# Self-attention phase: earlier slots for the projection, transpose and layer-norm jobs, and a smaller set of waits on the tensor engine ahead of the P·V products

A Trainium2 kernel in raw Bass, reviewed for correctness before it was run.

## The reference

~~~python
import numpy as np
import jax
import jax.numpy as jnp
def _softmax(x, axis=-1):
    return jax.nn.softmax(x, axis=axis)
def _gelu(x):
    return jax.nn.gelu(x, approximate=True)
def _silu(x):
    return jax.nn.silu(x)
def _sigmoid(x):
    return jax.nn.sigmoid(x)
def _layernorm(x, axis=-1, eps=1e-05):
    m = jnp.mean(x, axis=axis, keepdims=True)
    v = jnp.var(x, axis=axis, keepdims=True)
    return (x - m) / jnp.sqrt(v + eps)
def _scatter_add(tgt, idx, src, axis=0):
    return tgt.at[idx].add(src)
def _segment_sum(src, seg, n):
    return jax.ops.segment_sum(src, seg, n)
kernel_name = 'mk_xattn_seq_d2_seqx_r2_fe99fa'
def setup_inputs(seed: int=0):
    np.random.seed(seed)
    _w = jnp.asarray
    def _rec_inputs():
        import jax
        import jax.numpy as jnp
        _rk = jax.random.key(seed)
        x = -0.0002928 + 1 * jax.random.normal(jax.random.fold_in(_rk, 1), (8, 512, 512), jnp.float32)
        _lenS = 512 - jax.random.randint(jax.random.fold_in(_rk, 7), (8,), 0, max(1, 512 // 4) + 1, jnp.int32)
        _lenS2 = 77 - jax.random.randint(jax.random.fold_in(_rk, 8), (8,), 0, max(1, 77 // 4) + 1, jnp.int32)
        _ctx_768P = jax.random.normal(jax.random.fold_in(_rk, 11), (8, 16, 384), jnp.float32)
        _ctx_768c = jax.random.dirichlet(jax.random.fold_in(_rk, 511), 0.3 * jnp.ones((16,), jnp.float32), (8, 77))
        _ctx_768t = jnp.einsum('bsk,bkd->bsd', _ctx_768c, _ctx_768P)
        _ctx_768t = _ctx_768t * jax.lax.rsqrt(jnp.mean(jnp.square(_ctx_768t)) + 1e-12) * 0.953939
        ctx_768 = 2.09791e-05 + 1.00001 * (_ctx_768t + 0.3 * jax.random.normal(jax.random.fold_in(_rk, 611), (8, 77, 384), jnp.float32))
        return (x, ctx_768)
    x, ctx_768 = _rec_inputs()
    def _L0_xattn_setup():
        import jax, jax.numpy as jnp
        import numpy as np
        DIM1, DIM2, H = (512, 384, 16)
        HID = 4 * DIM1
        EPS = 1e-05
        def layernorm(x, w, b):
            mu = jnp.mean(x, axis=-1, keepdims=True)
            var = jnp.mean((x - mu) ** 2, axis=-1, keepdims=True)
            return (x - mu) * jax.lax.rsqrt(var + EPS) * w + b
        key = jax.random.key(seed)
        ks = jax.random.split(key, 12)
        s1 = 1.0 / np.sqrt(DIM1)
        s2 = 1.0 / np.sqrt(DIM2)
        sh = 1.0 / np.sqrt(HID)
        return {'x': jax.random.normal(ks[0], (4, 512, DIM1), jnp.float32), 'y': jax.random.normal(ks[1], (4, 512, DIM2), jnp.float32), 'ln1_w': jnp.ones((DIM1,), jnp.float32), 'ln1_b': jnp.zeros((DIM1,), jnp.float32), 'ln2_w': jnp.ones((DIM2,), jnp.float32), 'ln2_b': jnp.zeros((DIM2,), jnp.float32), 'ln3_w': jnp.ones((DIM1,), jnp.float32), 'ln3_b': jnp.zeros((DIM1,), jnp.float32), 'Wq': jax.random.uniform(ks[2], (DIM1, DIM1), jnp.float32, -s1, s1), 'Wkv': jax.random.uniform(ks[3], (DIM2, 2 * DIM1), jnp.float32, -s2, s2), 'Wproj': jax.random.uniform(ks[4], (DIM1, DIM1), jnp.float32, -s1, s1), 'bproj': jnp.zeros((DIM1,), jnp.float32), 'W1': jax.random.uniform(ks[5], (DIM1, HID), jnp.float32, -s1, s1), 'b1': jnp.zeros((HID,), jnp.float32), 'W2': jax.random.uniform(ks[6], (HID, DIM1), jnp.float32, -sh, sh), 'b2': jnp.zeros((DIM1,), jnp.float32)}
    _L0_xattn_all = _L0_xattn_setup()
    _L0_xattn_in = {k: v for k, v in _L0_xattn_all.items() if k in ('ln1_w', 'ln1_b', 'ln2_w', 'ln2_b', 'ln3_w', 'ln3_b', 'Wq', 'Wkv', 'Wproj', 'bproj', 'W1', 'b1', 'W2', 'b2')}
    del _L0_xattn_all
    def _L1_xattn_setup():
        import jax, jax.numpy as jnp
        import numpy as np
        B, S, L = (2, 1024, 256)
        WIDTH, HEADS, CTX = (512, 16, 384)
        HD = WIDTH // HEADS
        EPS = 1e-05
        def _layernorm(x, g, b):
            m = jnp.mean(x, axis=-1, keepdims=True)
            v = jnp.mean(jnp.square(x - m), axis=-1, keepdims=True)
            return (x - m) * jax.lax.rsqrt(v + EPS) * g + b
        def _mha(q_in, kv_in, wq, bq, wk, bk, wv, bv, wo, bo):
            b = q_in.shape[0]
            q = (q_in @ wq.T + bq).reshape(b, -1, HEADS, HD).transpose(0, 2, 1, 3)
            k = (kv_in @ wk.T + bk).reshape(b, -1, HEADS, HD).transpose(0, 2, 1, 3)
            v = (kv_in @ wv.T + bv).reshape(b, -1, HEADS, HD).transpose(0, 2, 1, 3)
            scores = jnp.einsum('bhqd,bhkd->bhqk', q, k) * HD ** (-0.5)
            p = jax.nn.softmax(scores, axis=-1)
            o = jnp.einsum('bhqk,bhkd->bhqd', p, v)
            o = o.transpose(0, 2, 1, 3).reshape(b, -1, WIDTH)
            return o @ wo.T + bo
        key = jax.random.key(seed)
        ks = jax.random.split(key, 32)
        def xav(k, shape, gain=1.0):
            fan_out, fan_in = shape
            a = gain * np.sqrt(6.0 / (fan_in + fan_out))
            return jax.random.uniform(k, shape, jnp.float32, -a, a)
        g2 = 1.0 / np.sqrt(2.0)
        inp = {'x': jax.random.normal(ks[0], (B, S, WIDTH), jnp.float32), 'context': jax.random.normal(ks[1], (B, L, CTX), jnp.float32), 'ln1_g': jnp.ones((WIDTH,), jnp.float32), 'ln1_b': jnp.zeros((WIDTH,), jnp.float32), 'ln2_g': jnp.ones((WIDTH,), jnp.float32), 'ln2_b': jnp.zeros((WIDTH,), jnp.float32), 'ln3_g': jnp.ones((WIDTH,), jnp.float32), 'ln3_b': jnp.zeros((WIDTH,), jnp.float32), 'sa_wq': xav(ks[2], (WIDTH, WIDTH), g2), 'sa_bq': jnp.zeros((WIDTH,), jnp.float32), 'sa_wk': xav(ks[3], (WIDTH, WIDTH), g2), 'sa_bk': jnp.zeros((WIDTH,), jnp.float32), 'sa_wv': xav(ks[4], (WIDTH, WIDTH), g2), 'sa_bv': jnp.zeros((WIDTH,), jnp.float32), 'sa_wo': xav(ks[5], (WIDTH, WIDTH), 1.0), 'sa_bo': jnp.zeros((WIDTH,), jnp.float32), 'ca_wq': xav(ks[6], (WIDTH, WIDTH), g2), 'ca_bq': jnp.zeros((WIDTH,), jnp.float32), 'ca_wk': xav(ks[7], (WIDTH, CTX), g2), 'ca_bk': jnp.zeros((WIDTH,), jnp.float32), 'ca_wv': xav(ks[8], (WIDTH, CTX), g2), 'ca_bv': jnp.zeros((WIDTH,), jnp.float32), 'ca_wo': xav(ks[9], (WIDTH, WIDTH), 1.0), 'ca_bo': jnp.zeros((WIDTH,), jnp.float32), 'mlp_w1': 0.02 * jax.random.normal(ks[10], (4 * WIDTH, WIDTH), jnp.float32), 'mlp_b1': jnp.zeros((4 * WIDTH,), jnp.float32), 'mlp_w2': 0.02 * jax.random.normal(ks[11], (WIDTH, 4 * WIDTH), jnp.float32), 'mlp_b2': jnp.zeros((WIDTH,), jnp.float32)}
        return inp
    _L1_xattn_all = _L1_xattn_setup()
    _L1_xattn_in = {k: v for k, v in _L1_xattn_all.items() if k in ('ln1_g', 'ln1_b', 'ln2_g', 'ln2_b', 'ln3_g', 'ln3_b', 'sa_wq', 'sa_bq', 'sa_wk', 'sa_bk', 'sa_wv', 'sa_bv', 'sa_wo', 'sa_bo', 'ca_wq', 'ca_bq', 'ca_wk', 'ca_bk', 'ca_wv', 'ca_bv', 'ca_wo', 'ca_bo', 'mlp_w1', 'mlp_b1', 'mlp_w2', 'mlp_b2')}
    del _L1_xattn_all
    return {'x': x, 'ctx_768': ctx_768, 'L0_xattn_ln1_w': _L0_xattn_in['ln1_w'], 'L0_xattn_ln1_b': _L0_xattn_in['ln1_b'], 'L0_xattn_ln2_w': _L0_xattn_in['ln2_w'], 'L0_xattn_ln2_b': _L0_xattn_in['ln2_b'], 'L0_xattn_ln3_w': _L0_xattn_in['ln3_w'], 'L0_xattn_ln3_b': _L0_xattn_in['ln3_b'], 'L0_xattn_Wq': _L0_xattn_in['Wq'], 'L0_xattn_Wkv': _L0_xattn_in['Wkv'], 'L0_xattn_Wproj': _L0_xattn_in['Wproj'], 'L0_xattn_bproj': _L0_xattn_in['bproj'], 'L0_xattn_W1': _L0_xattn_in['W1'], 'L0_xattn_b1': _L0_xattn_in['b1'], 'L0_xattn_W2': _L0_xattn_in['W2'], 'L0_xattn_b2': _L0_xattn_in['b2'], 'L1_xattn_ln1_g': _L1_xattn_in['ln1_g'], 'L1_xattn_ln1_b': _L1_xattn_in['ln1_b'], 'L1_xattn_ln2_g': _L1_xattn_in['ln2_g'], 'L1_xattn_ln2_b': _L1_xattn_in['ln2_b'], 'L1_xattn_ln3_g': _L1_xattn_in['ln3_g'], 'L1_xattn_ln3_b': _L1_xattn_in['ln3_b'], 'L1_xattn_sa_wq': _L1_xattn_in['sa_wq'], 'L1_xattn_sa_bq': _L1_xattn_in['sa_bq'], 'L1_xattn_sa_wk': _L1_xattn_in['sa_wk'], 'L1_xattn_sa_bk': _L1_xattn_in['sa_bk'], 'L1_xattn_sa_wv': _L1_xattn_in['sa_wv'], 'L1_xattn_sa_bv': _L1_xattn_in['sa_bv'], 'L1_xattn_sa_wo': _L1_xattn_in['sa_wo'], 'L1_xattn_sa_bo': _L1_xattn_in['sa_bo'], 'L1_xattn_ca_wq': _L1_xattn_in['ca_wq'], 'L1_xattn_ca_bq': _L1_xattn_in['ca_bq'], 'L1_xattn_ca_wk': _L1_xattn_in['ca_wk'], 'L1_xattn_ca_bk': _L1_xattn_in['ca_bk'], 'L1_xattn_ca_wv': _L1_xattn_in['ca_wv'], 'L1_xattn_ca_bv': _L1_xattn_in['ca_bv'], 'L1_xattn_ca_wo': _L1_xattn_in['ca_wo'], 'L1_xattn_ca_bo': _L1_xattn_in['ca_bo'], 'L1_xattn_mlp_w1': _L1_xattn_in['mlp_w1'], 'L1_xattn_mlp_b1': _L1_xattn_in['mlp_b1'], 'L1_xattn_mlp_w2': _L1_xattn_in['mlp_w2'], 'L1_xattn_mlp_b2': _L1_xattn_in['mlp_b2']}
def reference(x, ctx_768, L0_xattn_ln1_w, L0_xattn_ln1_b, L0_xattn_ln2_w, L0_xattn_ln2_b, L0_xattn_ln3_w, L0_xattn_ln3_b, L0_xattn_Wq, L0_xattn_Wkv, L0_xattn_Wproj, L0_xattn_bproj, L0_xattn_W1, L0_xattn_b1, L0_xattn_W2, L0_xattn_b2, L1_xattn_ln1_g, L1_xattn_ln1_b, L1_xattn_ln2_g, L1_xattn_ln2_b, L1_xattn_ln3_g, L1_xattn_ln3_b, L1_xattn_sa_wq, L1_xattn_sa_bq, L1_xattn_sa_wk, L1_xattn_sa_bk, L1_xattn_sa_wv, L1_xattn_sa_bv, L1_xattn_sa_wo, L1_xattn_sa_bo, L1_xattn_ca_wq, L1_xattn_ca_bq, L1_xattn_ca_wk, L1_xattn_ca_bk, L1_xattn_ca_wv, L1_xattn_ca_bv, L1_xattn_ca_wo, L1_xattn_ca_bo, L1_xattn_mlp_w1, L1_xattn_mlp_b1, L1_xattn_mlp_w2, L1_xattn_mlp_b2):
    import jax
    import jax.numpy as jnp
    def _L0_xattn_ref(x, y, ln1_w, ln1_b, ln2_w, ln2_b, ln3_w, ln3_b, Wq, Wkv, Wproj, bproj, W1, b1, W2, b2):
        import jax, jax.numpy as jnp
        import numpy as np
        DIM1, DIM2, H = (512, 384, 16)
        HID = 4 * DIM1
        EPS = 1e-05
        def layernorm(x, w, b):
            mu = jnp.mean(x, axis=-1, keepdims=True)
            var = jnp.mean((x - mu) ** 2, axis=-1, keepdims=True)
            return (x - mu) * jax.lax.rsqrt(var + EPS) * w + b
        B, N1, C1 = x.shape
        hd = C1 // H
        scale = hd ** (-0.5)
        xn = layernorm(x, ln1_w, ln1_b)
        yn = layernorm(y, ln2_w, ln2_b)
        q = (xn @ Wq).reshape(B, N1, H, hd).transpose(0, 2, 1, 3)
        kv = (yn @ Wkv).reshape(B, y.shape[1], 2, H, hd)
        k = kv[:, :, 0].transpose(0, 2, 1, 3)
        v = kv[:, :, 1].transpose(0, 2, 1, 3)
        attn = jax.nn.softmax(jnp.einsum('bhqd,bhkd->bhqk', q, k) * scale, axis=-1)
        o = jnp.einsum('bhqk,bhkd->bhqd', attn, v).transpose(0, 2, 1, 3).reshape(B, N1, C1)
        x = x + (o @ Wproj + bproj)
        h = jax.nn.gelu(layernorm(x, ln3_w, ln3_b) @ W1 + b1, approximate=False)
        x = x + (h @ W2 + b2)
        return x
    def _L1_xattn_ref(x, context, ln1_g, ln1_b, ln2_g, ln2_b, ln3_g, ln3_b, sa_wq, sa_bq, sa_wk, sa_bk, sa_wv, sa_bv, sa_wo, sa_bo, ca_wq, ca_bq, ca_wk, ca_bk, ca_wv, ca_bv, ca_wo, ca_bo, mlp_w1, mlp_b1, mlp_w2, mlp_b2):
        import jax, jax.numpy as jnp
        import numpy as np
        B, S, L = (2, 1024, 256)
        WIDTH, HEADS, CTX = (512, 16, 384)
        HD = WIDTH // HEADS
        EPS = 1e-05
        def _layernorm(x, g, b):
            m = jnp.mean(x, axis=-1, keepdims=True)
            v = jnp.mean(jnp.square(x - m), axis=-1, keepdims=True)
            return (x - m) * jax.lax.rsqrt(v + EPS) * g + b
        def _mha(q_in, kv_in, wq, bq, wk, bk, wv, bv, wo, bo):
            b = q_in.shape[0]
            q = (q_in @ wq.T + bq).reshape(b, -1, HEADS, HD).transpose(0, 2, 1, 3)
            k = (kv_in @ wk.T + bk).reshape(b, -1, HEADS, HD).transpose(0, 2, 1, 3)
            v = (kv_in @ wv.T + bv).reshape(b, -1, HEADS, HD).transpose(0, 2, 1, 3)
            scores = jnp.einsum('bhqd,bhkd->bhqk', q, k) * HD ** (-0.5)
            p = jax.nn.softmax(scores, axis=-1)
            o = jnp.einsum('bhqk,bhkd->bhqd', p, v)
            o = o.transpose(0, 2, 1, 3).reshape(b, -1, WIDTH)
            return o @ wo.T + bo
        h = _layernorm(x, ln1_g, ln1_b)
        x = x + _mha(h, h, sa_wq, sa_bq, sa_wk, sa_bk, sa_wv, sa_bv, sa_wo, sa_bo)
        h = _layernorm(x, ln2_g, ln2_b)
        x = x + _mha(h, context, ca_wq, ca_bq, ca_wk, ca_bk, ca_wv, ca_bv, ca_wo, ca_bo)
        h = _layernorm(x, ln3_g, ln3_b)
        h = jax.nn.gelu(h @ mlp_w1.T + mlp_b1, approximate=False) @ mlp_w2.T + mlp_b2
        return x + h
    x = _L0_xattn_ref(x, ctx_768, L0_xattn_ln1_w, L0_xattn_ln1_b, L0_xattn_ln2_w, L0_xattn_ln2_b, L0_xattn_ln3_w, L0_xattn_ln3_b, L0_xattn_Wq, L0_xattn_Wkv, L0_xattn_Wproj, L0_xattn_bproj, L0_xattn_W1, L0_xattn_b1, L0_xattn_W2, L0_xattn_b2)
    x = _L1_xattn_ref(x, ctx_768, L1_xattn_ln1_g, L1_xattn_ln1_b, L1_xattn_ln2_g, L1_xattn_ln2_b, L1_xattn_ln3_g, L1_xattn_ln3_b, L1_xattn_sa_wq, L1_xattn_sa_bq, L1_xattn_sa_wk, L1_xattn_sa_bk, L1_xattn_sa_wv, L1_xattn_sa_bv, L1_xattn_sa_wo, L1_xattn_sa_bo, L1_xattn_ca_wq, L1_xattn_ca_bq, L1_xattn_ca_wk, L1_xattn_ca_bk, L1_xattn_ca_wv, L1_xattn_ca_bv, L1_xattn_ca_wo, L1_xattn_ca_bo, L1_xattn_mlp_w1, L1_xattn_mlp_b1, L1_xattn_mlp_w2, L1_xattn_mlp_b2)
    return x
_drawn_inputs = setup_inputs
def setup_inputs(seed=0):
    import zlib
    import numpy as np
    out = dict(_drawn_inputs(seed))
    spreads = {'L0_xattn_ln1_w': (1.0, 0.6),
     'L0_xattn_ln1_b': (0.0, 0.8),
     'L0_xattn_ln2_w': (1.0, 0.2),
     'L0_xattn_ln2_b': (0.0, 0.1),
     'L0_xattn_ln3_w': (1.0, 0.2),
     'L0_xattn_ln3_b': (0.0, 0.367),
     'L0_xattn_bproj': (0.0, 0.1),
     'L0_xattn_b1': (0.0, 0.1),
     'L0_xattn_b2': (0.0, 0.1),
     'L1_xattn_ln1_g': (1.0, 0.2),
     'L1_xattn_ln1_b': (0.0, 0.1),
     'L1_xattn_ln2_g': (1.0, 0.6),
     'L1_xattn_ln2_b': (0.0, 0.8),
     'L1_xattn_ln3_g': (1.0, 0.2),
     'L1_xattn_ln3_b': (0.0, 0.431),
     'L1_xattn_sa_bq': (0.0, 2.0),
     'L1_xattn_sa_bk': (0.0, 2.0),
     'L1_xattn_sa_bv': (0.0, 0.1),
     'L1_xattn_sa_bo': (0.0, 0.1),
     'L1_xattn_ca_bq': (0.0, 0.8),
     'L1_xattn_ca_bk': (0.0, 2.0),
     'L1_xattn_ca_bv': (0.0, 0.1),
     'L1_xattn_ca_bo': (0.0, 0.1),
     'L1_xattn_mlp_b1': (0.0, 0.1),
     'L1_xattn_mlp_b2': (0.0, 0.1)}
    factors = {'L0_xattn_Wq': 2.895}
    for name, (base, spread) in spreads.items():
        noise = np.random.default_rng([zlib.crc32(name.encode()), seed]).standard_normal(out[name].shape)
        drawn = base * np.exp(spread * noise) if base else spread * noise
        out[name] = jnp.asarray(drawn.astype(out[name].dtype))
    for name, factor in factors.items():
        out[name] = (out[name] * factor).astype(out[name].dtype)
    return out
~~~

## The kernel before

This version passed the check below.

Parts that the change does not touch are left out, as marked.

~~~python
from contextlib import ExitStack
import numpy as np
import concourse.bass as bass
from concourse import mybir
F32 = mybir.dt.float32
F32R = mybir.dt.float32r
ACT = mybir.ActivationFunctionType
ALU = mybir.AluOpType
AX = mybir.AxisListType
P = 128
B, S, D = 8, 512, 512
L, CTX = 77, 384
H, HD = 16, 32
HID = 4 * D
KT = D // P
CT = CTX // P
TT = S // P
G = H // 4
JT = HID // P
GL = 4 * L
SCALE = HD ** -0.5
EPS = 1e-5
COLS = [("L0_ln1_w", D), ("L0_ln1_b", D), ("L0_ln2_w", CTX), ("L0_ln2_b", CTX), ("L0_ln3_w", D), ("L0_ln3_b", D),
# ... lines 24 to 26 left out
COL_AT, NCOL = {}, 0
# ... lines 28 to 46 left out
class Phase:
# ... lines 48 to 54 left out
    def sb(self, name, shape, dt=F32):
        return self.ctx.enter_context(self.nc.sbuf_tensor(f"{self.name}_{name}", shape, dt))
    def banks(self, name, n):
        return [self.ctx.enter_context(self.nc.psum_tensor(f"{self.name}_{name}{i}", [P, 512], F32)) for i in range(n)]
    def events(self, name, per=1, unit=1):
        self.sems.append(self.nc.alloc_semaphore(f"{self.name}_{name}"))
# ... lines 61 to 193 left out
def feed_forward(nc, name, cst, x_in, x_out, ln_w, ln_b, w1, b1, w2, b2_row):
    with ExitStack() as ctx:
# ... lines 196 to 213 left out
        FIRST = 4
# ... lines 215 to 323 left out
        def _(dve):
# ... lines 325 to 327 left out
            def weights_lo(i):
                wt.hi.wait(dve, i, 0)
                wt.lo.up(weight_lo(nc, wt, i))
            def stat(n, t):
                x.full[t].wait(dve, n, 0 if static(n, 0) else -1)
                x.e_st.up(ln_stats(nc, x, t))
            def aggregate(n):
                for t in range(TT):
                    x.e_st.wait(dve, n, t, ph.passed)
                    x.e_mv.up(ln_mean(nc, x, t))
            def normalise(n):
                x.e_rs.wait(dve, n, 0)
                for t in range(TT):
# ... lines 341 to 344 left out
            def pro():
                cst.wait_cols(dve)
                for t in range(TT):
                    stat(0, t)
                aggregate(0)
                normalise(0)
                weights_lo(0)
                for c in range(KT):
# ... lines 353 to 355 left out
            def body(b, par, last):
                for j in range(1, JT):
# ... lines 358 to 360 left out
                    if not last:
                        if 1 <= j < 5:
                            stat(b + 1, j - 1)
                        if j == 5:
                            aggregate(b + 1)
                        if j == 6:
                            normalise(b + 1)
                        if 8 <= j < 12:
                            hi(b + 1, j - 8, 1 - par)
# ... lines 370 to 373 left out
                    e_acc.wait(dve, b, t)
                    x.e_res.up(add_out(nc, x, acc[t], t))
            pairs(dve, pro, body)
        @block.gpsimd
        def _(pool):
            def layer_norm(n, par):
                x.e_mv.wait(pool, n, TT - 1, ph.passed)
                x.e_ve.up(ln_eps(nc, x))
                x.e_power.wait(pool, 0, 0)
                x.e_ve.wait(pool, n, 0)
                x.e_rs.up(ln_rsqrt(nc, x))
                for c in range(KT):
                    x.e_hh.wait(pool, n, c)
                    x.e_hl.up(ln_lo(nc, x, c, par))
            def pro():
                x.e_power.up(ln_power(nc, x))
                layer_norm(0, 0)
            def body(b, par, last):
                if not last:
                    layer_norm(b + 1, 1 - par)
                if static(b, 0):
                    x.bias_in.wait(pool, 0, 0)
                for t in range(TT):
                    x.full[t].wait(pool, b, 1 if last else 2)
                    x.e_xb.up(add_bias(nc, x, t))
            pairs(pool, pro, body)
def self_attention(nc, name, cst, x_in, x_out, ln_w, ln_b, wq, bq, wk, bk, wv, bv, wo, bo_row):
    with ExitStack() as ctx:
        ph = Phase(nc, ctx, name)
        W = {n: (ph.sb(f"{n}h", [P, KT, D], F32R), ph.sb(f"{n}l", [P, KT, D], F32R)) for n in ("wq", "wk", "wv", "wo")}
        stack = {n: ph.sb(f"stack_{n}", [P, 2, 4, S], F32R) for n in "qk"}
        parts = {n: ph.sb(f"parts_{n}", [P, 2, S], F32R) for n in "qk"}
        Vh, Vl = (ph.sb(n, [P, TT, D], F32R) for n in ("Vh", "Vl"))
        Vbh, Vbl = (ph.sb(n, [P, TT, 4, P], F32R) for n in ("Vbh", "Vbl"))
        Pr = ph.sb("Pr", [P, 2, TT, S])
        PTh, PTl = (ph.sb(n, [P, 2, S], F32R) for n in ("PTh", "PTl"))
        nmax, rsum, rinv = (ph.sb(n, [P, 2, TT]) for n in ("nmax", "rsum", "rinv"))
        bqs = ph.sb("bqs", [P, KT])
        oTh, oTl = ph.sb("oTh", [P, G, S], F32R), ph.sb("oTl", [P, G, S], F32R)
        x = token_buffers(ph, ln_w, ln_b, temps=1)
        x_old, x_new = token_tiles(x_in), token_tiles(x_out)
        wt = weight_staging(ph, [flat(Pr[:, i // 2, 2 * (i % 2):2 * (i % 2) + 2, :]) for i in range(4)])
        for n, w, scale in (("wq", wq, SCALE), ("wk", wk, 1.0), ("wv", wv, 1.0), ("wo", wo, 1.0)):
            add_matrix(wt, w, *W[n], scale)
        QK_CHUNKS, V_CHUNKS, CHUNKS = 4, 6, 8
        TILES = H * TT
        pj, s_bank, t_bank, o_bank = ph.banks("pj", 2), ph.banks("s", 3), ph.banks("t", 2), ph.banks("o", 1)[0]
        e_zero = ph.events("v_zero", 2)
        e_bqs = ph.events("bqs_set")
        e_v = ph.events("v", TT)
        e_vh, e_vl = ph.events("vh", TT), ph.events("vl", TT)
        e_vb = ph.events("vb", 2 * H)
        e_qk = ph.events("qk", 2 * G)
        e_qkh, e_qkl = ph.events("qkh", 2 * G), ph.events("qkl", 2 * G)
        e_stack = ph.events("stack", 2 * G, 16 * 8)
        e_s = ph.events("s", TILES)
        e_mx = ph.events("mx", TILES)
        e_ex = ph.events("ex", TILES)
        e_ri = ph.events("ri", TILES)
        e_pn = ph.events("pn", TILES)
        e_tp = ph.events("tp", TILES)
        e_ph, e_pl = ph.events("ph", TILES), ph.events("pl", TILES)
        e_pv = ph.events("pv", TILES)
        e_oh, e_ol = ph.events("oh", G), ph.events("ol", G)
        e_out = ph.events("out", TT)
        LEAD, LAG, S_BANKS = 6, 2, 3
        def s_before(s):
            return s - S_BANKS if s >= S_BANKS else (-1, -3, -2)[s]
        JOBS = {2: ("qk", 0, 1, 0), 4: ("qk", 0, 1, 1),
                7: ("O", -1, 0), 9: ("O", -1, 1), 12: ("O", -1, 2), 14: ("O", -1, 3),
                18: ("qk", 0, 2, 0), 21: ("qk", 0, 2, 1), 29: ("qk", 0, 3, 0), 34: ("qk", 0, 3, 1),
                36: ("T", 1, 0), 38: ("T", 1, 1), 40: ("T", 1, 2), 42: ("T", 1, 3),
                44: ("qk", 1, 0, 0), 46: ("qk", 1, 0, 1),
                51: ("V", 1, 0), 53: ("V", 1, 1), 56: ("V", 1, 2), 58: ("V", 1, 3)}
        def jobs(b, v, actions):
            if v in JOBS:
                kind, ahead, *which = JOBS[v]
                if exists(b + ahead):
                    actions[kind](b + ahead, *which)
        def tile(b, s):
            return (b, s) if s < TILES else (b + 1, s - TILES)
        block = ctx.enter_context(nc.Block())
        @block.sync
        def _(sp):
            def stacks(b, g):
                for i, n in enumerate("qk"):
                    e_qkl.wait(sp, b, 2 * g + i, ph.passed)
                    e_s.wait(sp, b, 4 * (g - 1) * TT - 1, ph.passed)
                    for j in range(4):
                        src = f32(parts[n][32 * j:32 * j + 32, :, :])
                        for half in range(2):
                            rows = src if n == "k" else src[:, half:half + 1, :].broadcast_to([HD, 2, S])
                            sp.dma_start(f32(stack[n][64 * half:64 * half + 64, g % 2, j, :]), rows)\
                              .then_inc(e_stack.sem, 16)
            def store(b):
                for t in range(TT):
                    x.e_res.wait(sp, b, t, ph.passed)
                    x.stored[t].up(sp.dma_start(x_new[b, t], x.xs[:, t, :]))
            def pro():
                for t in range(TT):
                    x.full[t].up(sp.dma_start(x.xs[:, t, :], x_old[0, t]))
                load_weights(sp, wt, 0, CHUNKS)
                x.bias_in.up(sp.dma_start(x.bias[:, :], bo_row.partition_broadcast(P)))
                stacks(0, 0)
            def body(b, last):
                stacks(b, 1)
                if static(b, 0):
                    x.e_tr.wait(sp, 0, KT - 1)
                else:
                    store(b - 1)
                if not last:
                    for t in range(TT):
                        x.stored[t].wait(sp, b - 1, 0, ph.passed)
                        x.full[t].up(sp.dma_start(x.xs[:, t, :], x_old[b + 1, t]))
                stacks(b, 2)
                stacks(b, 3)
                if last:
                    for t in range(TT):
                        x.stored[t].wait(sp, b - 1, 0)
                        x.full[t].up(sp.dma_start(x.xs[:, t, :], x_old[b, t]))
                    store(b)
                else:
                    x.e_tr.wait(sp, b + 1, KT - 1, ph.passed)
                    for t in range(TT):
                        x.full[t].up(sp.dma_start(x.xs[:, t, :], x_old[b, t]))
                    stacks(b + 1, 0)
            run(sp, pro, body)
            for t in range(TT):
                x.stored[t].wait(sp, B - 1, 0)
        @block.tensor
        def _(pe):
            def T(n, c):
                x.e_xn.wait(pe, n, TT - 1)
                if c < 2:
                    e_qkl.wait(pe, n, c - 2)
                else:
                    x.e_hf.wait(pe, n, c - 2)
                x.e_tr.up(ln_transpose(nc, x, pj[c % 2], c, cst.ident[:, :]))
            def qk(b, g, i):
                if g == 0:
                    x.e_hl.wait(pe, b, KT - 1)
                elif g == 1:
                    e_vl.wait(pe, b, 2 + i)
                elif g == 2 and not static(b, 0):
                    x.e_res.wait(pe, b - 1, 2 + i)
                else:
                    e_qkl.wait(pe, b, 2 * (g - 1) + i)
                wh, wl = W["w" + "qk"[i]]
                gs = slice(g * P, (g + 1) * P)
                for c in range(KT):
                    last = product(nc, pj[i][:, :], wh[:, c, gs], wl[:, c, gs], x.hTh[:, 0, c, :],
                                   x.hTl[:, 0, c, :], c == 0, c == KT - 1)
                e_qk.up(last)
            def V(b, t):
                if static(b, 0):
                    wt.lo.wait(pe, V_CHUNKS - 1, 0)
                if t < 2:
                    e_qkl.wait(pe, b, t)
                else:
                    e_vl.wait(pe, b, t - 2)
                ts = slice(t * P, (t + 1) * P)
                wh, wl = W["wv"]
                for c in range(KT):
                    last = product(nc, pj[t % 2][:, :], x.hTh[:, 0, c, ts], x.hTl[:, 0, c, ts], wh[:, c, :],
                                   wl[:, c, :], c == 0, c == KT - 1)
                e_v.up(last)
            def scores(b, s):
                h, qt = s // TT, s % TT
                g, j = h // 4, h % 4
                if qt == 0 and j == 0:
                    e_stack.wait(pe, b, 2 * g + 1)
                e_ex.wait(pe, b, s_before(s))
                e_s.up(nc.tensor.matmul(s_bank[s % S_BANKS][:, :], stack["q"][:, g % 2, j, qt * P:(qt + 1) * P],
                                        stack["k"][:, g % 2, j, :], start=True, stop=True))
            def P_transposed(b, v):
                h, pair, kp = v // 4, v // 2 % 2, v % 2
                if kp == 0:
                    e_pn.wait(pe, b, v + 1)
                e_pl.wait(pe, b, v - 2)
                for k in range(2):
                    for q in range(2):
                        kt, qt = 2 * kp + k, 2 * pair + q
                        last = nc.tensor.transpose(t_bank[v % 2][:, (2 * k + q) * P:(2 * k + q + 1) * P],
                                                   Pr[:, h % 2, qt, kt * P:(kt + 1) * P], cst.ident[:, :])
                e_tp.up(last)
            def PV(b, v):
                h, pair, kp = v // 4, v // 2 % 2, v % 2
                g, j = h // 4, h % 4
                if v % 4 == 0:
                    e_vb.wait(pe, b, 2 * h + 1)
                if v % 16 == 0:
                    e_ol.wait(pe, b, g - 1)
                e_pl.wait(pe, b, v)
                for k in range(2):
                    kt, cols = 2 * kp + k, slice(2 * k * P, 2 * (k + 1) * P)
                    last = product(nc, o_bank[:, 2 * pair * P:2 * (pair + 1) * P], Vbh[:, kt, j, :], Vbl[:, kt, j, :],
                                   PTh[:, v % 2, cols], PTl[:, v % 2, cols], v % 16 == 0 and k == 0,
                                   v % 16 == 15 and k == 1)
                e_pv.up(last)
            def O(b, t, last=False):
                if t == 0:
                    e_ol.wait(pe, b, G - 1)
                if t >= 2:
                    x.e_res.wait(pe, b, t - 2)
                elif last:
                    e_qkl.wait(pe, b, 6 + t)
                else:
                    e_qkl.wait(pe, b + 1, 2 + t)
                ts = slice(t * P, (t + 1) * P)
                wh, wl = W["wo"]
                for g in range(G):
                    m = product(nc, pj[t % 2][:, :], oTh[:, g, ts], oTl[:, g, ts], wh[:, g, :], wl[:, g, :],
                                g == 0, g == G - 1)
                e_out.up(m)
            def pro():
                cst.wait_ident(pe)
                for c in range(KT):
                    T(0, c)
                wt.lo.wait(pe, QK_CHUNKS - 1, 0)
                for i in range(2):
                    qk(0, 0, i)
                for t in range(TT):
                    V(0, t)
                for s in range(LEAD):
                    scores(0, s)
                wt.lo.wait(pe, CHUNKS - 1, 0)
            def body(b, last):
                for v in range(TILES):
                    jobs(b, v, {"qk": qk, "O": O, "T": T, "V": V})
                    if not (last and v + LEAD >= TILES):
                        scores(*tile(b, v + LEAD))
                    P_transposed(b, v)
                    if v >= LAG:
                        PV(b, v - LAG)
                    elif not static(b, 0):
                        PV(b - 1, v - LAG + TILES)
                if last:
                    for v in range(TILES - LAG, TILES):
                        PV(b, v)
                    for t in range(TT):
                        O(b, t, last=True)
            run(pe, pro, body)
        @block.scalar
        def _(act):
            def qk_hi(b, g, i):
                e_qk.wait(act, b, 2 * g + i)
                e_stack.wait(act, b, 2 * (g - 1) + i)
                e_qkh.up(add_hi(nc, parts["qk"[i]][:, 0, :], pj[i][:, :], (bqs if i == 0 else bk)[:, g:g + 1]))
            def v_hi(b, t):
                e_v.wait(act, b, t)
                e_vb.wait(act, b, -1)
                e_vh.up(add_hi(nc, Vh[:, t, :], pj[t % 2][:, :], None))
            def exp(b, s):
                h, qt = s // TT, s % TT
                e_mx.wait(act, b, s)
                e_tp.wait(act, b, (s - 8) // 2 * 2 + 1)
                e_ex.up(nc.scalar.activation(Pr[:, h % 2, qt, :], s_bank[s % S_BANKS][:, :], ACT.Exp,
                                             bias=nmax[:, h % 2, qt:qt + 1], accum_out=rsum[:, h % 2, qt:qt + 1]))
            def p_hi(b, v):
                e_tp.wait(act, b, v)
                e_pv.wait(act, b, v - 2)
                e_ph.up(add_hi(nc, PTh[:, v % 2, :], t_bank[v % 2][:, :], None))
            def o_hi(b, g):
                e_pv.wait(act, b, (4 * g + 4) * TT - 1)
                e_out.wait(act, b, -1)
                e_oh.up(add_hi(nc, oTh[:, g, :], o_bank[:, :], bv[:, g:g + 1]))
            def whole(n, c):
                x.e_tr.wait(act, n, c)
                x.e_hl.wait(act, n, c - x.temps)
                x.e_hf.up(ln_whole(nc, x, pj[c % 2], c))
            def weights_hi(first, end):
                for i in range(first, end):
                    wt.full[i % wt.ns].wait(act, i // wt.ns, 0)
                    wt.hi.up(weight_hi(nc, wt, i))
            def pro():
                cst.wait_cols(act)
                weights_hi(0, QK_CHUNKS)
                for c in range(KT):
                    whole(0, c)
                e_bqs.wait(act, 0, 0)
                for i in range(2):
                    qk_hi(0, 0, i)
                weights_hi(QK_CHUNKS, CHUNKS)
                for t in range(TT):
                    v_hi(0, t)
                for s in range(LEAD):
                    exp(0, s)
            def body(b, last):
                for v in range(TILES):
                    if v == LAG and not static(b, 0):
                        o_hi(b - 1, G - 1)
                    elif v % 16 == LAG and v > LAG:
                        o_hi(b, v // 16 - 1)
                    jobs(b, v, {"qk": qk_hi, "O": lambda n, t: None, "T": whole, "V": v_hi})
                    p_hi(b, v)
                    if not (last and v + LEAD >= TILES):
                        exp(*tile(b, v + LEAD))
                if last:
                    o_hi(b, G - 1)
            run(act, pro, body)
        @block.vector
        def _(dve):
            def qk_lo(b, g, i):
                e_qkh.wait(dve, b, 2 * g + i)
                n = "qk"[i]
                e_qkl.up(add_lo(nc, parts[n][:, 1, :], parts[n][:, 0, :], pj[i][:, :],
                                (bqs if i == 0 else bk)[:, g:g + 1]))
            def v_lo(b, t):
                e_vh.wait(dve, b, t)
                e_vl.up(add_lo(nc, Vl[:, t, :], Vh[:, t, :], pj[t % 2][:, :], None))
            def maximum(b, s):
                h, qt = s // TT, s % TT
                e_s.wait(dve, b, s)
                e_mx.up(nc.vector.reduce_max(nmax[:, h % 2, qt:qt + 1], s_bank[s % S_BANKS][:, :], AX.X, negate=True))
            def inverse(b, s):
                h, qt = s // TT, s % TT
                e_ex.wait(dve, b, s)
                e_ri.up(nc.vector.reciprocal(rinv[:, h % 2, qt:qt + 1], rsum[:, h % 2, qt:qt + 1]))
            def p_lo(b, v):
                e_ph.wait(dve, b, v)
                e_pl.up(add_lo(nc, PTl[:, v % 2, :], PTh[:, v % 2, :], t_bank[v % 2][:, :], None))
            def o_lo(b, g):
                e_oh.wait(dve, b, g)
                e_ol.up(add_lo(nc, oTl[:, g, :], oTh[:, g, :], o_bank[:, :], bv[:, g:g + 1]))
            def stat(n, t):
                x.full[t].wait(dve, n, 0 if static(n, 0) else -1)
                x.e_st.up(ln_stats(nc, x, t))
            def aggregate(n):
                for t in range(TT):
                    x.e_st.wait(dve, n, t, ph.passed)
                    x.e_mv.up(ln_mean(nc, x, t))
            def normalise(n, t):
                x.e_rs.wait(dve, n, 0)
                x.e_xn.up(ln_normalise(nc, x, t))
            def hi(n, c):
                x.e_hf.wait(dve, n, c)
                x.e_hh.up(ln_hi(nc, x, c))
            def weights_lo(first, end):
                for i in range(first, end):
                    wt.hi.wait(dve, i, 0)
                    wt.lo.up(weight_lo(nc, wt, i))
            def add_output(b, t):
                x.e_xb.wait(dve, b, t)
                e_out.wait(dve, b, t)
                x.e_res.up(add_out(nc, x, pj[t % 2], t))
            def pro():
                cst.wait_cols(dve)
                e_bqs.up(nc.vector.tensor_scalar(bqs[:, :], bq, SCALE, None, ALU.mult))
                for t in range(TT):
                    stat(0, t)
                aggregate(0)
                for t in range(TT):
                    normalise(0, t)
                weights_lo(0, QK_CHUNKS)
                for c in range(KT):
                    hi(0, c)
                e_bqs.wait(dve, 0, 0)
                for i in range(2):
                    qk_lo(0, 0, i)
                weights_lo(QK_CHUNKS, CHUNKS)
                for t in range(TT):
                    v_lo(0, t)
                for s in range(LEAD):
                    maximum(0, s)
                    if s:
                        inverse(0, s - 1)
            def body(b, last):
                for v in range(TILES):
                    if v == LAG and not static(b, 0):
                        o_lo(b - 1, G - 1)
                    elif v % 16 == LAG and v > LAG:
                        o_lo(b, v // 16 - 1)
                    jobs(b, v, {"qk": qk_lo, "O": add_output, "T": hi, "V": v_lo})
                    if not (last and v + LEAD >= TILES):
                        maximum(*tile(b, v + LEAD))
                    p_lo(b, v)
                    if not (last and v + LEAD - 1 >= TILES):
                        inverse(*tile(b, v + LEAD - 1))
                    if not last:
                        if 22 <= v < 26:
                            stat(b + 1, v - 22)
                        if v == 26:
                            aggregate(b + 1)
                        if 28 <= v < 32:
                            normalise(b + 1, v - 28)
                if last:
                    o_lo(b, G - 1)
                    for t in range(TT):
                        add_output(b, t)
            run(dve, pro, body)
        @block.gpsimd
        def _(pool):
            def normal(b, s):
                h, qt = s // TT, s % TT
                e_ri.wait(pool, b, s, ph.passed)
                p = Pr[:, h % 2, qt, :]
                e_pn.up(nc.gpsimd.tensor_scalar(p, p, rinv[:, h % 2, qt:qt + 1], 0.0, ALU.mult, ALU.add))
            def place_v(b, h):
                j = h % 4
                e_pv.wait(pool, b, (h - 4) * TT + TT - 1, ph.passed)
                if h == 0:
                    e_vl.wait(pool, b, TT - 1, ph.passed)
                for dst, src in ((Vbh, Vh), (Vbl, Vl)):
                    e_vb.up(nc.gpsimd.tensor_copy(dst[:, :, j, HD * j:HD * (j + 1)],
                                                  f32(src[:, :, HD * h:HD * (h + 1)])))
            def pro():
                x.e_power.up(ln_power(nc, x))
                x.e_mv.wait(pool, 0, TT - 1)
                x.e_ve.up(ln_eps(nc, x))
                x.e_power.wait(pool, 0, 0)
                x.e_ve.wait(pool, 0, 0)
                x.e_rs.up(ln_rsqrt(nc, x))
                for z in (Vbh, Vbl):
                    e_zero.up(nc.gpsimd.memset(f32(z[:, :, :, :]), 0.0))
                for c in range(KT):
                    x.e_hh.wait(pool, 0, c)
                    x.e_hl.up(ln_lo(nc, x, c))
                x.bias_in.wait(pool, 0, 0)
                e_zero.wait(pool, 0, 1)
                for h in range(3):
                    place_v(0, h)
                for s in range(LEAD - 1):
                    normal(0, s)
            def body(b, last):
                for v in range(TILES):
                    if v % 4 == 2 and v // 4 + 3 < H:
                        place_v(b, v // 4 + 3)
                    if not (last and v + LEAD - 1 >= TILES):
                        normal(*tile(b, v + LEAD - 1))
                    if not last:
                        if v == 26:
                            x.e_mv.wait(pool, b + 1, TT - 1, ph.passed)
                            x.e_ve.up(ln_eps(nc, x))
                            x.e_ve.wait(pool, b + 1, 0)
                            x.e_rs.up(ln_rsqrt(nc, x))
                        if JOBS.get(v, "-")[0] == "T":
                            x.e_hh.wait(pool, b + 1, JOBS[v][2])
                            x.e_hl.up(ln_lo(nc, x, JOBS[v][2]))
                        if v >= TILES - 3:
                            place_v(b + 1, v - (TILES - 3))
                    if v in (48, 50, 52, 54):
                        x.full[(v - 48) // 2].wait(pool, b, 1 if last else 2)
                        x.e_xb.up(add_bias(nc, x, (v - 48) // 2))
            run(pool, pro, body)
def context_kv(nc, name, cst, ctx_in, ln, wk, bk, wv, Kh, Kl, V, later):
    with ExitStack() as ctx:
        ph = Phase(nc, ctx, name)
        N = B * L
        x = ph.sb("x", [L, B, CTX])
        cTh, cTl = ph.sb("cTh", [P, CT, N], F32R), ph.sb("cTl", [P, CT, N], F32R)
        tmp = ph.sb("tmp", [P, 2, GL])
        W = [(ph.sb(f"w{n}h", [P, CT, D], F32R), ph.sb(f"w{n}l", [P, CT, D], F32R)) for n in "kv"]
        wt = weight_staging(ph, [ph.sb(f"stage{i}", [P, CT * D]) for i in range(2)])
        for (wh, wl), w in zip(W, (wk, wv)):
            add_matrix(wt, w, wh, wl, rows=CT)
        stats, mv, ve, rs, power = (ph.sb(n, [L, B, k]) for n, k in
                                    (("stats", 6), ("mv", 2), ("ve", 1), ("rs", 1), ("power", 1)))
        banks = ph.banks("bank", 8)
        e_x = ph.events("x", 1, 16)
        e_st, e_mv, e_ve, e_rs, e_pw = (ph.events(n) for n in ("st", "mv", "ve", "rs", "pw"))
        e_xn = ph.events("xn")
        e_t = ph.events("t")
        e_hf = ph.events("hf")
        e_hh = ph.events("hh")
        e_hl = ph.events("hl")
        e_k = ph.events("k")
        e_kh, e_kc = ph.events("kh"), ph.events("kc")
        e_v, e_vc = ph.events("v"), ph.events("vc")
        tiles = [(half, c) for half in range(2) for c in range(CT)]
        keys = [(g, half) for g in range(G) for half in range(2)]
        NT, NK = len(tiles), len(keys)
        block = ctx.enter_context(nc.Block())
        @block.sync
        def _(sp):
            e_x.up(sp.dma_start(x[:, :, :], ctx_in.rearrange("b l d -> l b d")))
            load_weights(sp, wt, 0, 2)
            load_weights(sp, later, 0, len(later.chunks))
        @block.vector
        def _(dve):
            cst.wait_cols(dve)
            e_x.wait(dve, 0, 0)
            if ln:
                for b in range(B):
                    e_st.up(nc.vector.bn_stats(stats[:, b, :], x[:, b, :]))
                for b in range(B):
                    e_st.wait(dve, b, 0)
                    e_mv.up(nc.vector.bn_aggr(mv[:, b, :], stats[:, b, :]))
                e_rs.wait(dve, 0, 0)
                for b in range(B):
                    e_xn.up(nc.vector.tensor_scalar(x[:, b, :], x[:, b, :], mv[:, b, 0:1], rs[:, b, :],
                                                    ALU.subtract, ALU.mult))
            wt.hi.wait(dve, 0, 0)
            wt.lo.up(weight_lo(nc, wt, 0))
            for u, (half, c) in enumerate(tiles):
                lo, hi = cTl[:, c, half * GL:(half + 1) * GL], cTh[:, c, half * GL:(half + 1) * GL]
                if ln:
                    e_t.wait(dve, u, 0)
                    e_hl.wait(dve, u - 2, 0)
                    e_hf.up(nc.vector.tensor_scalar(tmp[:, u % 2, :], banks[u][:, 0:GL], ln[0][:, c:c + 1],
                                                    ln[1][:, c:c + 1], ALU.mult, ALU.add))
                    e_hh.wait(dve, u, 0)
# ... lines 875 to 949 left out
def cross_attention(nc, name, cst, x_in, x_out, ctx_in, ln_w, ln_b, ctx_ln, wq, bq, wk, bk, wv, bv, wo, bo_row):
    with ExitStack() as ctx:
# ... lines 952 to 954 left out
        W = {n: (ph.sb(f"{n}h", [P, KT, D], F32R), ph.sb(f"{n}l", [P, KT, D], F32R)) for n in ("wq", "wo")}
# ... lines 956 to 970 left out
        TILES = G * TT
# ... lines 972 to 975 left out
        e_kb = ph.events("kb", 1, 16 * 8)
        e_vb = ph.events("vb", 8)
        e_q = ph.events("q", G)
        e_qh, e_ql = ph.events("qh", G), ph.events("ql", G)
# ... lines 980 to 984 left out
        e_tp = ph.events("tp", H)
        e_ph, e_pl = ph.events("ph", H), ph.events("pl", H)
        e_pv = ph.events("pv", H)
        e_oh, e_ol = ph.events("oh", G), ph.events("ol", G)
        e_out = ph.events("out", TT)
        LEAD, LAG, S_BANKS = 8, 2, 2
        JOBS = {1: ("Q", 1, 0), 2: ("Q", 1, 1), 3: ("O", -1, 0), 4: ("O", -1, 1), 5: ("O", -1, 2), 6: ("O", -1, 3),
# ... lines 992 to 1048 left out
        def _(pe):
# ... lines 1050 to 1079 left out
            def P_transposed(b, h):
                g, j = h // 4, h % 4
                if j == 0:
                    e_pn.wait(pe, b, g * TT + TT - 1)
                e_pl.wait(pe, b, h - 2)
                for qt in range(TT):
                    last = nc.tensor.transpose(t_bank[j % 2][0:L, qt * P:(qt + 1) * P],
                                               Pr[:, g, qt, j * L:(j + 1) * L], cst.ident[:, :])
                e_tp.up(last)
            def PV(b, h):
                g, j = h // 4, h % 4
                if j == 0:
                    e_ol.wait(pe, b, g - 2)
                    e_vb.wait(pe, b, 2 * g + 1)
                e_pl.wait(pe, b, h)
                e_pv.up(product(nc, o_bank[g % 2][:, :], Vbh[0:L, g, j, :], Vbl[0:L, g, j, :], PTh[:, j % 2, :],
                                PTl[:, j % 2, :], j == 0, j == 3))
# ... lines 1097 to 1190 left out
        def _(dve):
# ... lines 1192 to 1201 left out
            def p_lo(b, h):
                e_ph.wait(dve, b, h)
                e_pl.up(add_lo(nc, PTl[:, h % 2, :], PTh[:, h % 2, :], t_bank[h % 2][0:L, :], None))
            def o_lo(b, g):
                e_oh.wait(dve, b, g)
                e_ol.up(add_lo(nc, oTl[:, g, :], oTh[:, g, :], o_bank[g % 2][:, :], None if bv is None else bv[:, g:g + 1]))
            def stat(n, t):
                x.full[t].wait(dve, n, 0)
                x.e_st.up(ln_stats(nc, x, t))
            def aggregate(n):
                for t in range(TT):
                    x.e_st.wait(dve, n, t, ph.passed)
                    x.e_mv.up(ln_mean(nc, x, t))
            def normalise(n, t):
                x.e_rs.wait(dve, n, 0)
                x.e_xn.up(ln_normalise(nc, x, t))
# ... lines 1218 to 1224 left out
            def layer_norm(n):
                for t in range(TT):
                    stat(n, t)
                aggregate(n)
                for t in range(TT):
                    normalise(n, t)
            def pro():
                if bq is not None:
# ... lines 1233 to 1246 left out
            def body(b, par, last):
                for v in range(H):
# ... lines 1249 to 1258 left out
                    if exists(b + 2):
                        if 1 <= v < 5:
                            stat(b + 2, v - 1)
                        if v == 5:
                            aggregate(b + 2)
                        if 7 <= v < 11:
                            normalise(b + 2, v - 7)
                if last:
                    o_lo(b, G - 1)
# ... lines 1268 to 1271 left out
        def _(pool):
            def place_v(n, g, before):
# ... lines 1274 to 1276 left out
                e_pv.wait(pool, n - 1, 4 * g + 3, ph.passed)
                e_vb.up(nc.gpsimd.tensor_copy(diagonal(Vbh[0:L, g, :, :]), src))
                e_vb.wait(pool, n, 2 * g, ph.passed)
                e_vb.up(nc.gpsimd.tensor_tensor(diagonal(Vbl[0:L, g, :, :]), src, f32(diagonal(Vbh[0:L, g, :, :])),
                                                ALU.subtract))
                e_vb.wait(pool, n, 2 * g + 1, ph.passed)
            def normal(b, s):
                e_ri.wait(pool, b, s, ph.passed)
# ... lines 1285 to 1334 left out
class Constants:
    def __init__(self, nc, ctx, cols):
        self.nc = nc
        self.ident = ctx.enter_context(nc.sbuf_tensor("ident", [P, P], F32))
        self.cols = ctx.enter_context(nc.sbuf_tensor("cols", [P, NCOL], F32))
        self.s_ident, self.s_cols = (ctx.enter_context(nc.semaphore(n)) for n in ("s_ident", "s_cols"))
# ... lines 1341 to 1357 left out
def program(nc, a, out):
    with ExitStack() as ctx:
        cst = Constants(nc, ctx, a["cols"])
        c = cst.col
        x = [a["x"]] + [nc.dram_tensor(f"x_{i}", (B * S, D), F32).ap() for i in range(1, 5)] + [out]
# ... lines 1363 to 1374 left out
def kernel(**inputs):
# ... lines 1376 to 1390 left out
    aps = {k: nc.dram_tensor(f"in_{k}", w.shape, mybir.dt.from_np(w.dtype), kind="ExternalInput").ap()
           for k, w in arrays.items()}
    out = nc.dram_tensor("out", (B * S, D), F32, kind="ExternalOutput").ap()
# ... lines 1394 to 1397 left out
~~~

## The change

The self-attention loop interleaves 64 score tiles per batch with projection, transpose, layer-norm and output jobs. This version moves the group-2 k projection, the group-3 q/k projections and the next batch's layer norm and transposes one to five tiles earlier, to spread that work more evenly. It also drops two waits in `PV` that the tensor engine's preceding `P_transposed` waits are meant to cover. The one place where `PV` runs without a preceding `P_transposed`, the tail of the last batch, gets its own `e_pl` wait.

~~~diff
--- before.py
+++ after.py
@@ -440,11 +440,11 @@
         def s_before(s):
             return s - S_BANKS if s >= S_BANKS else (-1, -3, -2)[s]
         JOBS = {2: ("qk", 0, 1, 0), 4: ("qk", 0, 1, 1),
                 7: ("O", -1, 0), 9: ("O", -1, 1), 12: ("O", -1, 2), 14: ("O", -1, 3),
-                18: ("qk", 0, 2, 0), 21: ("qk", 0, 2, 1), 29: ("qk", 0, 3, 0), 34: ("qk", 0, 3, 1),
-                36: ("T", 1, 0), 38: ("T", 1, 1), 40: ("T", 1, 2), 42: ("T", 1, 3),
-                44: ("qk", 1, 0, 0), 46: ("qk", 1, 0, 1),
+                18: ("qk", 0, 2, 0), 20: ("qk", 0, 2, 1), 26: ("qk", 0, 3, 0), 29: ("qk", 0, 3, 1),
+                32: ("T", 1, 0), 34: ("T", 1, 1), 36: ("T", 1, 2), 38: ("T", 1, 3),
+                43: ("qk", 1, 0, 0), 46: ("qk", 1, 0, 1),
                 51: ("V", 1, 0), 53: ("V", 1, 1), 56: ("V", 1, 2), 58: ("V", 1, 3)}
         def jobs(b, v, actions):
             if v in JOBS:
                 kind, ahead, *which = JOBS[v]
@@ -558,13 +558,10 @@
                 e_tp.up(last)
             def PV(b, v):
                 h, pair, kp = v // 4, v // 2 % 2, v % 2
                 g, j = h // 4, h % 4
-                if v % 4 == 0:
-                    e_vb.wait(pe, b, 2 * h + 1)
                 if v % 16 == 0:
                     e_ol.wait(pe, b, g - 1)
-                e_pl.wait(pe, b, v)
                 for k in range(2):
                     kt, cols = 2 * kp + k, slice(2 * k * P, 2 * (k + 1) * P)
                     last = product(nc, o_bank[:, 2 * pair * P:2 * (pair + 1) * P], Vbh[:, kt, j, :], Vbl[:, kt, j, :],
                                    PTh[:, v % 2, cols], PTl[:, v % 2, cols], v % 16 == 0 and k == 0,
@@ -608,8 +605,9 @@
                     elif not static(b, 0):
                         PV(b - 1, v - LAG + TILES)
                 if last:
                     for v in range(TILES - LAG, TILES):
+                        e_pl.wait(pe, b, v)
                         PV(b, v)
                     for t in range(TT):
                         O(b, t, last=True)
             run(pe, pro, body)
@@ -749,14 +747,14 @@
                     p_lo(b, v)
                     if not (last and v + LEAD - 1 >= TILES):
                         inverse(*tile(b, v + LEAD - 1))
                     if not last:
-                        if 22 <= v < 26:
-                            stat(b + 1, v - 22)
-                        if v == 26:
+                        if 20 <= v < 24:
+                            stat(b + 1, v - 20)
+                        if v == 24:
                             aggregate(b + 1)
-                        if 28 <= v < 32:
-                            normalise(b + 1, v - 28)
+                        if 26 <= v < 30:
+                            normalise(b + 1, v - 26)
                 if last:
                     o_lo(b, G - 1)
                     for t in range(TT):
                         add_output(b, t)
@@ -800,9 +798,9 @@
                         place_v(b, v // 4 + 3)
                     if not (last and v + LEAD - 1 >= TILES):
                         normal(*tile(b, v + LEAD - 1))
                     if not last:
-                        if v == 26:
+                        if v == 24:
                             x.e_mv.wait(pool, b + 1, TT - 1, ph.passed)
                             x.e_ve.up(ln_eps(nc, x))
                             x.e_ve.wait(pool, b + 1, 0)
                             x.e_rs.up(ln_rsqrt(nc, x))
~~~

## The check

The check is the build for the chip, then a run in the instruction-level simulator with its race detector on. The run must end, and the outputs must be finite and agree with the reference within bounds. The ways it can end:

A. it passes
B. a data race: two accesses to the same memory (SBUF, PSUM or DRAM) that nothing orders, a PSUM bank conflict among them
C. a semaphore race: a wait that different increments can meet, or an increment or clear that is not ordered with a wait and can change what the wait sees
D. deadlock or hang: instructions wait on each other for ever, whether the build finds the cycle, the simulator stops, or the run times out
E. NaN or inf turns up in an output or on the way
F. wrong values: finite, but they differ from the reference by more than the check allows
G. a read of memory that was never written or still holds another tile's data, or an access out of bounds
H. the build refuses the kernel: no space, an operand or instruction that the hardware rules do not allow, or a check of the builder such as low-precision accumulation
I. the chip stops the program with an error

## The review, before the run

**`Vbh`/`Vbl` (least trust).** Pool writes them in `place_v`, and PE reads them in `PV`. The direct edge `e_vb.wait(pe, b, 2 * h + 1)` is gone. What remains is `e_pn.wait(pe, b, v + 1)` in `P_transposed`, signalled by a later Pool instruction.
- Heads 3 and up: `place_v(b, h)` runs at Pool v = 4h-10, before `normal(b, 4h-5)`. `PV(b, 4h)` runs at v = 4h+2, after the wait on `e_pn(b, 4h+3)`. That leaves ample margin.
- Head 0 of the next batch is the tight case. At v = 61 Pool runs `normal(b+1, 2)`, then `place_v(b+1, 0)`. At v = 62 it runs `normal(b+1, 3)`. `PV(b+1, 0)` follows `P_transposed(b+1, 2)`, which waits for `e_pn(b+1, 3)`. This is covered by exactly one Pool instruction.
- Heads 1 and 2 need `e_pn(b+1, 7)` and `e_pn(b+1, 11)`, both issued after their placements.
- Batch 0 places heads 0 to 2 in `pro` before any `normal`.
- The zero fill is covered by `e_zero.wait(pool, 0, 1)`.

So the order rests on Pool completing in issue order. The Trainium skill's "GPSIMD Engine Reference" says that an instruction completes only when all eight cores finish, and that each core takes instructions in turn. A later completion therefore implies the earlier one. The stale-read hazard described there concerns Pool reading across cores, not a PE wait.

Whether the race detector accepts this can be judged from the version that passed.
- `P_transposed` issues four transposes and signals only the last, so PE order counts.
- On DVE, `weight_lo(6)` reads stage 2, which is `Pr[:, 1, 0:2]`. `exp(0, 4)` overwrites `Pr[:, 1, 0]`.
- PE has waited only for `wt.lo` chunk 5 by then. ACT reaches chunk 6 only through later DVE signals such as `e_mx`.

No equivalent Pool case is visible, so some doubt stays.

**`PTh`/`PTl`.** `P_transposed(b, v)` waits on `e_pl(b, v - 2)`, which is exactly the tile `PV(b, v - LAG)` uses. For v = 0 and 1, index v-2 counts back to tiles 62 and 63 of the previous batch. The tail adds `e_pl.wait(pe, b, v)`. `PTh` is covered because `p_lo` waits on `e_ph`. Reuse is guarded by `e_pv(b, v - 2)` in `p_hi`.

**`pj` banks.**
- Group 2 at 18 and 20 waits on `e_res(b-1, 2+i)` from jobs 12 and 14.
- Group 3 at 26 and 29 waits on `e_qkl(b, 4+i)`.
- `T` at 32 and 34 waits on `e_qkl(b, 6+c)`.
- The next batch's qk at 43 and 46 waits on `e_hl(b+1, 3)`, produced at Pool v = 38.

**`hTh`/`hTl`.** They are overwritten from v = 32. ACT and DVE have already waited for `qk(b, 3, 1)` at v = 29.

**`parts` and `stack`.** `qk_hi(b, 3, i)` still waits on `e_stack(b, 4+i)`. Group 2 is needed by `scores(b, 32)` at v = 26, after the job at 20. Group 3 needs `e_s(b, 31)` from v = 25 and is used at v = 42. The q and k DMAs share one counter, but that shape is unchanged, and the prologue already overlapped them.

**Layer norm.** `stat` runs at 20–23 and `aggregate` at 24. Pool's epsilon and rsqrt step moves to 24 as well, and `normalise` runs at 26–29, before `T` at 32. Pool's `ln_lo` follows `JOBS`, so it moves with the table. The xs load precedes `stat`, since its stores depend on add-output jobs that end at v = 14.

**Deadlock.** At v = 34, ACT runs `o_hi(b, 1)` (needs PE v = 33), then `whole` (needs `e_hl` from Pool v = 32). Pool's v = 34 `place_v(b, 11)` needs `e_pv(b, 31)` from PE v = 33. Pool v = 24 takes `normal(b, 29)` first, which DVE frees before its `aggregate`. Every edge points to an earlier step or an earlier item of the same step.

**Semaphores.** Increment counts are unchanged. The final `e_vb` increments now have no direct waiter, but they precede the last `e_pn`, which PE consumes. ACT's `e_vb.wait(act, b, -1)` remains.

**Numerics, shapes and dtypes.** Untouched.

Chances: A 77%, B 13%, C 3%, D 3%, E 1%, F 1%, G 1%, H 0.5%, I 0.5%.

Forecast: A

## The result

The version failed with a semaphore race.

~~~text
SemaphoreRace: Activation (I-15175) waits for semaphore $139 L1sa_stack >= 640, which can be met by SP (I-11039) (incremented it to 528), SP (I-11040) (incremented it to 544), SP (I-11041) (incremented it to 560), SP (I-11042) (incremented it to 576), SP (I-11043) (incremented it to 592), SP (I-11044) (incremented it to 608), SP (I-11045) (incremented it to 624), SP (I-11046) (incremented it to 640) and also by SP (I-11049) (incremented it to 656), SP (I-11050) (incremented it to 672), SP (I-11051) (incremented it to 688), SP (I-11052) (incremented it to 704), SP (I-11053) (incremented it to 720), SP (I-11054) (incremented it to 736), SP (I-11055) (incremented it to 752), SP (I-11056) (incremented it to 768): on hardware the wait may pass after either.
~~~

## The repair

A later version passed the same check. Against the failing version:

~~~diff
--- before.py
+++ after.py
@@ -419,38 +419,38 @@
         TILES = H * TT
         pj, s_bank, t_bank, o_bank = ph.banks("pj", 2), ph.banks("s", 3), ph.banks("t", 2), ph.banks("o", 1)[0]
         e_zero = ph.events("v_zero", 2)
         e_bqs = ph.events("bqs_set")
         e_v = ph.events("v", TT)
         e_vh, e_vl = ph.events("vh", TT), ph.events("vl", TT)
         e_vb = ph.events("vb", 2 * H)
         e_qk = ph.events("qk", 2 * G)
         e_qkh, e_qkl = ph.events("qkh", 2 * G), ph.events("qkl", 2 * G)
-        e_stack = ph.events("stack", 2 * G, 16 * 8)
+        e_stack = {n: ph.events(f"stack_{n}", G, 16 * 8) for n in "qk"}
         e_s = ph.events("s", TILES)
         e_mx = ph.events("mx", TILES)
         e_ex = ph.events("ex", TILES)
         e_ri = ph.events("ri", TILES)
         e_pn = ph.events("pn", TILES)
         e_tp = ph.events("tp", TILES)
         e_ph, e_pl = ph.events("ph", TILES), ph.events("pl", TILES)
         e_pv = ph.events("pv", TILES)
         e_oh, e_ol = ph.events("oh", G), ph.events("ol", G)
         e_out = ph.events("out", TT)
         LEAD, LAG, S_BANKS = 6, 2, 3
         def s_before(s):
             return s - S_BANKS if s >= S_BANKS else (-1, -3, -2)[s]
         JOBS = {2: ("qk", 0, 1, 0), 4: ("qk", 0, 1, 1),
                 7: ("O", -1, 0), 9: ("O", -1, 1), 12: ("O", -1, 2), 14: ("O", -1, 3),
-                18: ("qk", 0, 2, 0), 20: ("qk", 0, 2, 1), 26: ("qk", 0, 3, 0), 29: ("qk", 0, 3, 1),
-                32: ("T", 1, 0), 34: ("T", 1, 1), 36: ("T", 1, 2), 38: ("T", 1, 3),
-                43: ("qk", 1, 0, 0), 46: ("qk", 1, 0, 1),
-                51: ("V", 1, 0), 53: ("V", 1, 1), 56: ("V", 1, 2), 58: ("V", 1, 3)}
+                18: ("qk", 0, 2, 0), 20: ("qk", 0, 2, 1), 27: ("qk", 0, 3, 0), 34: ("qk", 0, 3, 1),
+                35: ("T", 1, 0), 37: ("T", 1, 1), 39: ("T", 1, 2), 41: ("T", 1, 3),
+                45: ("qk", 1, 0, 0), 47: ("qk", 1, 0, 1),
+                50: ("V", 1, 0), 53: ("V", 1, 1), 56: ("V", 1, 2), 58: ("V", 1, 3)}
         def jobs(b, v, actions):
             if v in JOBS:
                 kind, ahead, *which = JOBS[v]
                 if exists(b + ahead):
                     actions[kind](b + ahead, *which)
         def tile(b, s):
             return (b, s) if s < TILES else (b + 1, s - TILES)
         block = ctx.enter_context(nc.Block())
         @block.sync
@@ -458,19 +458,19 @@
             def stacks(b, g):
                 for i, n in enumerate("qk"):
                     e_qkl.wait(sp, b, 2 * g + i, ph.passed)
                     e_s.wait(sp, b, 4 * (g - 1) * TT - 1, ph.passed)
                     for j in range(4):
                         src = f32(parts[n][32 * j:32 * j + 32, :, :])
                         for half in range(2):
                             rows = src if n == "k" else src[:, half:half + 1, :].broadcast_to([HD, 2, S])
                             sp.dma_start(f32(stack[n][64 * half:64 * half + 64, g % 2, j, :]), rows)\
-                              .then_inc(e_stack.sem, 16)
+                              .then_inc(e_stack[n].sem, 16)
             def store(b):
                 for t in range(TT):
                     x.e_res.wait(sp, b, t, ph.passed)
                     x.stored[t].up(sp.dma_start(x_new[b, t], x.xs[:, t, :]))
             def pro():
                 for t in range(TT):
                     x.full[t].up(sp.dma_start(x.xs[:, t, :], x_old[0, t]))
                 load_weights(sp, wt, 0, CHUNKS)
                 x.bias_in.up(sp.dma_start(x.bias[:, :], bo_row.partition_broadcast(P)))
@@ -535,19 +535,20 @@
                 wh, wl = W["wv"]
                 for c in range(KT):
                     last = product(nc, pj[t % 2][:, :], x.hTh[:, 0, c, ts], x.hTl[:, 0, c, ts], wh[:, c, :],
                                    wl[:, c, :], c == 0, c == KT - 1)
                 e_v.up(last)
             def scores(b, s):
                 h, qt = s // TT, s % TT
                 g, j = h // 4, h % 4
                 if qt == 0 and j == 0:
-                    e_stack.wait(pe, b, 2 * g + 1)
+                    for n in "qk":
+                        e_stack[n].wait(pe, b, g)
                 e_ex.wait(pe, b, s_before(s))
                 e_s.up(nc.tensor.matmul(s_bank[s % S_BANKS][:, :], stack["q"][:, g % 2, j, qt * P:(qt + 1) * P],
                                         stack["k"][:, g % 2, j, :], start=True, stop=True))
             def P_transposed(b, v):
                 h, pair, kp = v // 4, v // 2 % 2, v % 2
                 if kp == 0:
                     e_pn.wait(pe, b, v + 1)
                 e_pl.wait(pe, b, v - 2)
                 for k in range(2):
@@ -609,19 +610,19 @@
                         e_pl.wait(pe, b, v)
                         PV(b, v)
                     for t in range(TT):
                         O(b, t, last=True)
             run(pe, pro, body)
         @block.scalar
         def _(act):
             def qk_hi(b, g, i):
                 e_qk.wait(act, b, 2 * g + i)
-                e_stack.wait(act, b, 2 * (g - 1) + i)
+                e_stack["qk"[i]].wait(act, b, g - 1)
                 e_qkh.up(add_hi(nc, parts["qk"[i]][:, 0, :], pj[i][:, :], (bqs if i == 0 else bk)[:, g:g + 1]))
             def v_hi(b, t):
                 e_v.wait(act, b, t)
                 e_vb.wait(act, b, -1)
                 e_vh.up(add_hi(nc, Vh[:, t, :], pj[t % 2][:, :], None))
             def exp(b, s):
                 h, qt = s // TT, s % TT
                 e_mx.wait(act, b, s)
                 e_tp.wait(act, b, (s - 8) // 2 * 2 + 1)
~~~

## Which parts matter

Each of these was run through the same check:

- only the part of the repair at lines 444 to 447 (from `18: ("qk", 0, 2, 0), 20: ("qk", 0, 2, 1), 26: ("qk", 0, 3, 0), 29: ("q`) of the failing version: passed the check

## Why

The fault is in two places that meet at tile step 26. One is the new table entry `26: ("qk", 0, 3, 0)`. The other is the shared counter `e_stack = ph.events("stack", 2 * G, 16 * 8)`.

**The counts.** Each of the eight items in a batch is eight DMAs of 16, which makes 128. SP's `stacks(b, g)` issues item 2g for q and then item 2g+1 for k. For group 2, q carries the counter from 512 to 640 and k carries it from 640 to 768. These are the two sets in the message: 528 to 640 and 656 to 768.

**The wait.** `e_stack.wait(act, b, 2 * (g - 1) + i)` in `qk_hi(b, 3, 0)` asks for item 4, which is 5 × 128 = 640. It protects the q half of `parts`, which this call is about to overwrite.

SP does not wait for the q DMAs to land before it issues the k DMAs. It waits only for `e_qkl` item 5 and `e_s` item 15. Both sets can therefore be in flight, and increments from k can fill the count while q DMAs are still reading `parts["q"]`.

**Why the earlier version passed.** PE's `scores(b, 32)` runs at v = 32 - LEAD = 26. It starts group 2, so it waits for item 2·2+1 = 5, which is 768. The old job `qk(b, 3, 0)` stood at v = 29.

ACT reaches its `e_stack` wait only after `e_qk.wait(act, b, 2 * g + i)`. That item was signalled by PE after the wait on 768, so the whole count had already arrived when ACT asked for 640.

**What the change did.** In PE's `body`, `jobs(...)` stands before `scores(*tile(b, v + LEAD))`. At v = 26 the projection is now issued and signalled before the wait on 768 in the same step. ACT's wait on 640 is then ordered after nothing that includes the k DMAs.

The other groups keep their margin:
- Group 1: `scores(b, 0)` waits before the batch starts, and the job is at 2.
- Group 2: `scores(b, 16)` waits at v = 10, and the job is at 18.
- Next batch, group 0: `scores(b, 48)` waits at v = 42, and the job is at 43.

By the same reading, PE's own wait on 768 at v = 26 had also become ambiguous. The group-3 q DMAs depend on the projection issued just before it. The tool did not report this.

**The repair.** The run of lines 444 to 447 alone passed, so the new job slots are enough. The entry that matters is 26 → 27: the projection now follows PE's wait on 768. That is a real order. No DMA that takes this counter beyond 768 can be issued until that projection has been made, so 768 means that everything issued on it has landed.

The other slots moved on those lines have no part in the fault by this argument. They were not separated in the run, so moving 26 to 27 alone is not run.

The split into `e_stack["q"]` and `e_stack["k"]` goes at the shared counter itself. A q wait can then be met only by q DMAs, and the next q group is issued only after ACT has passed its q wait. It should cure the fault even with the job at 26, but alone it is not run.

The removal of the waits from `PV` and the shifted layer-norm steps stay in the version that passed. They did not cause this failure.

The source of `run` is left out, but by these counts the tool flagged batch 0.

## On a chip

Yes, it could do harm, depending on timing. The Trainium skill's page "DMA: Bandwidth & Descriptors" says that when two DMAs in flight share a semaphore, early completions of the later one can fill the count before the earlier one has landed. By the code, ACT could then write group 3's values over `parts["q"]` while group 2's DMAs are still reading it, which would give wrong q data with no error; no run shown measures this.

## The review in hindsight

The review forecast A and gave C 3%. The step that went wrong reads: "The q and k DMAs share one counter, but that shape is unchanged, and the prologue already overlapped them." It saw the shared counter and assumed that an unchanged counter needs no new check. The order that made the counter safe came from the job slots, and those had moved.

The prologue is no precedent for a wait on the q item alone. There the first wait for the DMAs issued in it is `scores(0, 0)`, which asks for item 1, both q and k.

Both facts needed were in the review: "Group 2 is needed by `scores(b, 32)` at v = 26" and "Group 3 at 26 and 29". Putting them side by side and reading PE's `body`, where `jobs` comes before `scores`, shows the signal for group 3 leaving before the wait on 768. After that, ACT's wait on 640 stands with the 656 to 768 increments unordered.

The review spent most of its doubt on `Vbh` and the dropped waits, and those waits are still absent in the repair that passed. Its reading there, that the remaining waits cover `PV`, agrees with that run.

## What to carry to other kernels

When a counter is shared by two streams of DMAs, check at each wait for an intermediate value whether later increments can be in flight before the ones it counts have landed. If they can, look for another wait that orders it after those later increments. Before moving work in a schedule table, find that other wait and check that the moved item still comes after it, down to the order of calls within one step. A semaphore for each stream removes competition between the streams; check as well that the next group of the same stream is held back until the earlier group has landed.
